# A change to a kernel

A Trainium2 kernel in Tile. Each change is traced through the code before it is run; then its result is given, and at the end why.

## The inputs

From the reference program:

~~~python
kernel_name = 'mk_adj_ffn_d2_adj_256_076f19'
~~~

The reference program's inputs, by name, type and shape:

~~~text
x: float32 [2708, 256]
adj: float32 [2708, 2708]
L0_gnn_weight: float32 [256, 256]
L0_gnn_conv_weight1: float32 [256, 1]
L0_gnn_conv_weight2: float32 [256, 1]
L0_gnn_bias: float32 [256]
L0_ffn_ln1_w: float32 [256]
L0_ffn_ln2_w: float32 [256]
L0_ffn_wq: float32 [256, 256]
L0_ffn_wk: float32 [128, 256]
L0_ffn_wv: float32 [128, 256]
L0_ffn_wo: float32 [256, 256]
L0_ffn_router_w: float32 [8, 256]
L0_ffn_w1: float32 [8, 682, 256]
L0_ffn_w2: float32 [8, 256, 682]
L0_ffn_w3: float32 [8, 682, 256]
L1_gnn_W: float32 [256, 256]
L1_gnn_b: float32 [256]
L1_gnn_S: float32 [512]
L1_ffn_router_w: float32 [8, 256]
L1_ffn_w1: float32 [8, 682, 256]
L1_ffn_w2: float32 [8, 256, 682]
L1_ffn_w3: float32 [8, 682, 256]
~~~

## The kernel

This version passes the check below. Parts that the changes do not touch are left out, as marked.

~~~python
from contextlib import ExitStack
import numpy as np
import concourse.bass as bass
import concourse.tile as tile
from concourse import mybir
from concourse._compat import with_exitstack
from concourse.masks import make_causal_mask, make_identity
F32 = mybir.dt.float32
# ... lines 9 to 14 stand in the diff
C = 256
KC = C // P
NT = (N + P - 1) // P
GW = 512
GROUPS = [(c, min(GW, N - c)) for c in range(0, N, GW)]
NH, NKV, HD = 4, 2, 64
NREP = NH // NKV
# ... lines 22 to 51 stand in the diff
    for i, w in enumerate((w_gnn0, w_gnn1)):
        wt = const.tile([P, KC, C], F32, name=f"wg{i}")
        nc.scalar.dma_start(out=wt, in_=w.rearrange("(k p) c -> p k c", p=P))
        wg.append(wt)
    brow = const.tile([P, 2, C], F32, name="brow")
    nc.scalar.dma_start(out=brow.rearrange("p a c -> p (a c)"), in_=bias_rows.to_broadcast([P, 2 * C]))
    rw = []
    for i, w in enumerate((r0, r1)):
        wt = const.tile([P, KC, NE], F32, name=f"rw{i}")
        nc.scalar.dma_start(out=wt, in_=w.rearrange("(k p) e -> p k e", p=P))
        rw.append(wt)
    ident = const.tile([P, P], F32, name="ident")
    make_identity(nc, ident)
    offdiag = const.tile([P, P], F32, name="offdiag")
    nc.vector.tensor_scalar(offdiag, ident, -1.0, 1.0, ALU.mult, ALU.add)
    mhalf = const.tile([P, 1], F32, name="mhalf")
    nc.gpsimd.memset(mhalf, -0.5)
# ... lines 69 to 74 stand in the diff
        rs = small.tile([P, 1], F32, tag="prs", name="prs")
        nc.gpsimd.tensor_tensor(out=rs[:r], in0=v[:r], in1=mhalf[:r], op=ALU.pow)
        return rs
    def layernorm(dst, src, r):
        st = small.tile([P, nc.vector.BN_STATS_DIM], F32, tag="st", name="st")
        nc.vector.bn_stats(out=st[:r], in_=src)
        mv = small.tile([P, nc.vector.BN_AGGR_DIM], F32, tag="mv", name="mv")
        nc.vector.bn_aggr(out=mv[:r], in_=st[:r])
        rs = power_mhalf(mv[:r, 1:2], r, 1.0, 1e-5)
        nc.vector.tensor_scalar(dst, src, mv[:r, 0:1], rs[:r], ALU.subtract, ALU.mult)
    def rmsnorm(dst, src, r):
        sq = rowp.tile([P, C], F32, tag="sq", name="sq")
        ss = small.tile([P, 1], F32, tag="ss", name="ss")
        nc.vector.scalar_tensor_tensor(sq[:r], src, 1.0, src, ALU.mult, ALU.mult, accum_out=ss[:r])
        rs = power_mhalf(ss[:r], r, 1.0 / C, 1e-6)
        nc.vector.tensor_scalar(dst, src, rs[:r], None, ALU.mult)
    def transpose_row(dst, src, r, psum, weight=None):
        pt = psum.tile([P, KC, P], F32, tag="tr", name="pt")
        for k in range(KC):
            nc.tensor.transpose(pt[:, k, :r], src[:r, k * P:(k + 1) * P], ident[:r, :r])
        if weight is None:
            nc.scalar.copy(dst, pt[:, :, :r])
        else:
# ... lines 98 to 104 stand in the diff
            keep = s.enter_context(tc.tile_pool(name=f"gkeep{layer}", bufs=1))
            adjp = s.enter_context(tc.tile_pool(name=f"adjp{layer}", bufs=3))
            h = keep.tile([P, NT, C], F32, name=f"h{layer}")
            dst_row = keep.tile([P, N], F32, name=f"dst_row{layer}")
            src_col = keep.tile([P, NT], F32, name=f"src_col{layer}")
            def load_adj(t):
                a = adjp.tile([P, N], F32, tag="adj", name=f"adj{layer}_{t}")
                nc.sync.dma_start(out=a[:rows(t)], in_=adj[t * P:t * P + rows(t), :])
                return a
            ahead = [load_adj(t) for t in range(2)]
            with tc.tile_pool(name=f"gprep{layer}", bufs=1) as prep, \
                    tc.tile_pool(name=f"gps{layer}", bufs=2, space=PSUM) as ps:
                xnT = prep.tile([P, KC, N], F32, name="xnT")
                hT = prep.tile([P, KC, N], F32, name="hT")
                vb = prep.tile([P, KC, P], F32, name="vb")
                for k in range(KC):
                    nc.vector.tensor_copy(vb[:, k, :], vec[:, v_dst + k:v_dst + k + 1].to_broadcast([P, P]))
                for t in range(NT):
                    r = rows(t)
                    xn = rowp.tile([P, C], F32, tag="xn", name="xn")
                    layernorm(xn[:r], X[:r, t, :], r)
                    transpose_row(xnT[:, :, t * P:t * P + r], xn, r, ps)
                psc = ps.tile([P, NT], F32, tag="psc", name="psc", bufs=1)
                for c0, wd in GROUPS:
                    for co in range(KC):
                        ph = ps.tile([P, GW], F32, tag="ph", name="ph")
                        for k in range(KC):
                            nc.tensor.matmul(ph[:, :wd], w[:, k, co * P:(co + 1) * P], xnT[:, k, c0:c0 + wd],
                                             start=(k == 0), stop=(k == KC - 1))
                        if layer == 0:
                            nc.scalar.copy(hT[:, co, c0:c0 + wd], ph[:, :wd])
                        else:
                            nc.scalar.activation(hT[:, co, c0:c0 + wd], ph[:, :wd], AF.Identity,
                                                 bias=vec[:, V_B1 + co:V_B1 + co + 1])
                    for t in range(c0 // P, (c0 + wd + P - 1) // P):
                        r = rows(t)
                        pn = ps.tile([P, C], F32, tag="pn", name="pn", bufs=1)
                        for k in range(KC):
                            nc.tensor.matmul(pn[:r], xnT[:, k, t * P:t * P + r], w[:, k, :],
                                             start=(k == 0), stop=(k == KC - 1))
                        if layer == 0:
                            nc.vector.tensor_copy(h[:r, t, :], pn[:r])
                        else:
                            nc.vector.tensor_tensor(h[:r, t, :], pn[:r], brow[:r, 1, :], ALU.add)
                        for k in range(KC):
                            nc.tensor.matmul(psc[:r, t:t + 1], hT[:, k, t * P:t * P + r],
                                             vec[:, v_src + k:v_src + k + 1],
                                             start=(k == 0), stop=(k == KC - 1))
                    pb = ps.tile([P, GW], F32, tag="pb", name="pb", bufs=1)
                    for k in range(KC):
                        nc.tensor.matmul(pb[:, :wd], vb[:, k, :], hT[:, k, c0:c0 + wd],
                                         start=(k == 0), stop=(k == KC - 1))
                    nc.vector.tensor_copy(dst_row[:, c0:c0 + wd], pb[:, :wd])
                nc.vector.tensor_copy(src_col[:, :NT - 1], psc[:, :NT - 1])
                r = rows(NT - 1)
                nc.vector.tensor_copy(src_col[:r, NT - 1:], psc[:r, NT - 1:])
            with tc.tile_pool(name=f"gwork{layer}", bufs=3) as work, \
                    tc.tile_pool(name=f"gpt{layer}", bufs=4) as ptp, \
                    tc.tile_pool(name=f"gps2{layer}", bufs=3, space=PSUM) as ps, \
                    tc.tile_pool(name=f"gpo{layer}", bufs=2, space=PSUM) as pso:
                def softmax_row(t, a):
                    r = rows(t)
                    u = work.tile([P, N], F32, tag="u", name=f"u{layer}_{t}")
                    nc.scalar.activation(u[:r], dst_row[:r], AF.Identity, bias=src_col[:r, t:t + 1])
                    slope = 0.2 if layer == 0 else 0.01
                    nc.vector.scalar_tensor_tensor(u[:r], u[:r], slope, u[:r], ALU.mult, ALU.max)
                    if layer == 1:
                        nc.vector.tensor_scalar(a[:r], a[:r], 0.0, NEG, ALU.is_equal, ALU.mult)
                        nc.vector.tensor_tensor(a[:r, t * P:t * P + r], a[:r, t * P:t * P + r],
                                                offdiag[:r, :r], ALU.mult)
                    nc.vector.tensor_tensor(u[:r], u[:r], a[:r], ALU.add)
                    nm = small.tile([P, 1], F32, tag="nm", name="nm")
                    nc.vector.tensor_reduce(nm[:r], u[:r], AX.X, ALU.max, negate=True)
                    sm = small.tile([P, 1], F32, tag="sm", name="sm")
                    nc.scalar.activation(u[:r], u[:r], AF.Exp, bias=nm[:r], accum_out=sm[:r])
                    ri = small.tile([P, 1], F32, tag="ri", name="ri")
                    nc.vector.reciprocal(ri[:r], sm[:r])
                    if layer == 1:
                        nc.vector.tensor_scalar(ri[:r], ri[:r], -1.0, None, ALU.mult)
                    return u, ri
                def aggregate(t, u):
                    r = rows(t)
                    po = pso.tile([P, C], F32, tag="po", name="po")
                    def product(j0, pT):
                        for j in range(j0, min(j0 + 4, NT)):
                            nc.tensor.matmul(po[:r], pT[:rows(j), j - j0, :r], h[:rows(j), j, :],
                                             start=(j == 0), stop=(j == NT - 1))
                    last = None
                    for b, j0 in enumerate(range(0, NT, 4)):
                        js = range(j0, min(j0 + 4, NT))
                        pt = ps.tile([P, 4, P], F32, tag="pt", name="pt")
                        pT = ptp.tile([P, 4, P], F32, tag="pT", name="pT")
                        for j in js:
                            nc.tensor.transpose(pt[:rows(j), j - j0, :r], u[:r, j * P:j * P + rows(j)],
                                                ident[:r, :r])
                        full = sum(rows(j) == P for j in js)
                        if b % 2:
                            nc.vector.tensor_copy(pT[:, :full, :r], pt[:, :full, :r])
                        else:
                            nc.scalar.copy(pT[:, :full, :r], pt[:, :full, :r])
                        if full < len(js):
                            q = rows(NT - 1)
                            nc.vector.tensor_copy(pT[:q, full, :r], pt[:q, full, :r])
                        if last is not None:
                            product(*last)
                        last = (j0, pT)
                    product(*last)
                    return po
                def finish(t, po, ri):
                    r = rows(t)
                    xt = X[:r, t, :]
                    if layer == 0:
                        nc.vector.scalar_tensor_tensor(xt, po[:r], ri[:r], xt, ALU.mult, ALU.add)
                        nc.gpsimd.tensor_tensor(out=xt, in0=xt, in1=brow[:r, 0, :], op=ALU.add)
                    else:
                        z = rowp.tile([P, C], F32, tag="z", name="z")
                        nc.vector.tensor_scalar(z[:r], po[:r], ri[:r], 88.0, ALU.mult, ALU.min)
                        nc.scalar.activation(z[:r], z[:r], AF.Exp)
                        nc.vector.tensor_scalar(z[:r], z[:r], 1.0, None, ALU.add)
                        nc.vector.reciprocal(z[:r], z[:r])
                        nc.gpsimd.tensor_tensor(out=xt, in0=xt, in1=z[:r], op=ALU.add)
                nxt = softmax_row(0, ahead[0])
                for t in range(NT):
                    cur = nxt
                    if t + 2 < NT:
                        ahead.append(load_adj(t + 2))
                    if t + 1 < NT:
# ... lines 232 to 238 stand in the diff
            kT = ap.tile([HA, NKV, N], F32, name="kT")
            V = ap.tile([P, NT, NKV, HA], F32, name="V")
            wo_sb = ap.tile([HA, NH, C], F32, name="wo_sb")
            nc.vector.memset(wo_sb[0:1], 0.0)
            nc.scalar.dma_start(out=wo_sb[1:HA], in_=wo.rearrange("(h d) c -> d h c", d=HD))
            ones = ap.tile([1, HA], F32, name="ones")
            nc.vector.memset(ones, 1.0)
            cmask = ap.tile([P, P], F32, name="cmask")
            make_causal_mask(nc, cmask, mask_val=NEG)
            cmaskT = ap.tile([P, P], F32, name="cmaskT")
            nc.gpsimd.memset(cmaskT, 0.0)
            nc.gpsimd.affine_select(out=cmaskT, in_=cmaskT, compare_op=ALU.is_ge, fill=NEG, base=0,
                                    pattern=[[1, P]], channel_multiplier=-1)
            nc.vector.memset(qT[:, NT - 1, :, :], 0.0)
            nc.vector.memset(V[:, :, :, 0:1], 1.0)
            with tc.tile_pool(name="af", bufs=2) as af, \
                    tc.tile_pool(name="afp", bufs=1, space=PSUM) as afp, \
                    tc.tile_pool(name="afs", bufs=3, space=PSUM) as afs:
                tb = af.tile([P, NT, 2 * HD], F32, name="tb", bufs=1)
                nc.scalar.dma_start(out=tb, in_=tab.rearrange("p (t d) -> p t d", t=NT))
                wq_sb = af.tile([P, KC, 2 * C], F32, name="wq_sb", bufs=1)
                nc.scalar.dma_start(out=wq_sb, in_=wqkv.rearrange("(k p) d -> p k d", p=P))
                def front(t):
                    r = rows(t)
                    layernorm(XB[:r, t, :], X[:r, t, :], r)
                    hn = rowp.tile([P, C], F32, tag="xn", name="hn")
                    rmsnorm(hn[:r], XB[:r, t, :], r)
                    hT = af.tile([P, KC, P], F32, tag="hT", name="hTt")
                    transpose_row(hT[:, :, :r], hn, r, afp, V_LN1)
                    pq = afp.tile([P, 2 * C], F32, tag="qkv", name="pq")
                    for k in range(KC):
                        nc.tensor.matmul(pq[:r], hT[:, k, :r], wq_sb[:, k, :],
                                         start=(k == 0), stop=(k == KC - 1))
                    nqk = NH + NKV
                    z = pq[:r, :nqk * HD].rearrange("p (h d) -> p h d", d=HD)
                    half = HD // 2
                    def over(a, b):
                        return tb[:r, t, a:b].unsqueeze(1).to_broadcast([r, nqk, b - a])
                    ra = af.tile([P, nqk, HD], F32, tag="ra", name="ra")
                    rb = af.tile([P, nqk, HD], F32, tag="rb", name="rb")
                    nc.vector.tensor_tensor(ra[:r], z, over(0, HD), ALU.mult)
                    nc.vector.tensor_tensor(rb[:r, :, :half], z[:, :, half:], over(HD, HD + half), ALU.mult)
                    nc.vector.tensor_tensor(rb[:r, :, half:], z[:, :, :half], over(HD + half, 2 * HD), ALU.mult)
                    nc.scalar.copy(V[:r, t, :, 1:], pq[:r, nqk * HD:].rearrange("p (h d) -> p h d", d=HD))
                    qk = af.tile([P, nqk, HA], F32, tag="qk", name="qk")
                    nc.gpsimd.memset(qk[:, :NH, 0:1], 0.0)
                    nc.gpsimd.memset(qk[:, NH:, 0:1], 1.0)
                    nc.gpsimd.tensor_tensor(out=qk[:r, :, 1:], in0=ra[:r], in1=rb[:r], op=ALU.add)
                    pqT = afp.tile([HA, NH, P], F32, tag="pqT", name="pqT")
                    for i in range(NH):
                        nc.tensor.transpose(pqT[:, i, :r], qk[:r, i, :], ident[:r, :r])
                    nc.scalar.copy(qT[:, t, :, :r], pqT[:, :, :r])
                    pkT = afp.tile([HA, NKV, P], F32, tag="pkT", name="pkT")
                    for i in range(NKV):
                        nc.tensor.transpose(pkT[:, i, :r], qk[:r, NH + i, :], ident[:r, :r])
                    nc.scalar.copy(kT[:, :, t * P:t * P + r], pkT[:, :, :r])
                def row_max(t):
                    r = rows(t)
                    end = t * P + r
                    chunks = [(c, min(GW, end - c)) for c in range(0, end, GW)]
                    mx = small.tile([P, NH, len(GROUPS)], F32, tag="mx", name="mx")
                    for i in range(NH):
                        for n, (c0, wd) in enumerate(chunks):
# ... lines 302 to 304 left out
                            if c0 + wd == end:
                                d = sc[:r, wd - r:wd]
                                nc.vector.tensor_tensor(d, d, cmask[:r, :r], ALU.add)
                            nc.vector.tensor_reduce(mx[:r, i, n:n + 1], sc[:r, :wd], AX.X, ALU.max)
                    nm = small.tile([P, NH], F32, tag="nmh", name="nmh")
                    nc.vector.tensor_reduce(nm[:r], mx[:r, :, :len(chunks)], AX.X, ALU.max, negate=True)
                    pm = afp.tile([1, NH, P], F32, tag="pm", name="pm")
                    for i in range(NH):
                        nc.tensor.transpose(pm[:, i, :r], nm[:r, i:i + 1], ident[:r, :r])
                    nc.vector.tensor_copy(qT[0:1, t, :, :r], pm[:, :, :r])
                for t in range(NT):
                    front(t)
                    if t:
                        row_max(t - 1)
                row_max(NT - 1)
            with tc.tile_pool(name="ab", bufs=2) as ab, \
                    tc.tile_pool(name="abe", bufs=4) as abe, \
                    tc.tile_pool(name="abs", bufs=3, space=PSUM) as abs_, \
                    tc.tile_pool(name="abo", bufs=2, space=PSUM) as abo, \
                    tc.tile_pool(name="abm", bufs=1, space=PSUM) as abm:
                W2 = NREP * P
                for t0 in range(0, NT, 2):
                    yT = ab.tile([HA, NKV, 2, NREP, P], F32, tag="yT", name="yT")
                    for g in range(NKV):
                        o = abo.tile([HA, 2 * W2], F32, tag="o", name="o")
                        nb = t0 + 2
                        def value(sb, e):
                            nc.tensor.matmul(o, V[:rows(sb), sb, g, :], e[:rows(sb)],
                                             start=(sb == 0), stop=(sb == nb - 1))
                        last = None
                        for sb in range(nb):
                            r = rows(sb)
                            c0 = W2 if sb == t0 + 1 else 0
                            heads = qT[:, t0 + (sb == t0 + 1):t0 + 2, g * NREP:(g + 1) * NREP, :]
                            st = abs_.tile([P, 2 * W2], F32, tag="st", name="stt")
                            nc.tensor.matmul(st[:r, c0:], kT[:, g, sb * P:sb * P + r], heads,
                                             start=True, stop=True)
                            if sb >= t0:
                                d = st[:r, c0:c0 + W2].rearrange("p (h c) -> p h c", h=NREP)
                                nc.vector.tensor_tensor(
                                    d, d, cmaskT[:r].unsqueeze(1).to_broadcast([r, NREP, P]), ALU.add)
                            e = abe.tile([P, 2 * W2], F32, tag="e", name="e")
                            if c0:
                                nc.gpsimd.memset(e[:r, :c0], 0.0)
                            nc.scalar.activation(e[:r, c0:], st[:r, c0:], AF.Exp, scale=1.0 / HD ** 0.5)
                            if last is not None:
                                value(*last)
                            last = (sb, e)
                        value(*last)
                        osb = ab.tile([HA, 2 * W2], F32, tag="osb", name="osb")
                        nc.scalar.copy(osb, o)
                        ri = ab.tile([1, 2 * W2], F32, tag="rio", name="rio")
                        nc.vector.reciprocal(ri, osb[0:1])
                        bc = abm.tile([HA, 2 * W2], F32, tag="bc", name="bc")
                        nc.tensor.matmul(bc, ones, ri, start=True, stop=True)
                        nc.vector.tensor_tensor(yT[:, g].rearrange("d j h c -> d (j h c)"), osb, bc, ALU.mult)
                    for j in range(2):
                        t = t0 + j
                        r = rows(t)
                        pw = abm.tile([P, C], F32, tag="pw", name="pw", bufs=2)
                        for i in range(NH):
                            nc.tensor.matmul(pw[:r], yT[:, i // NREP, j, i % NREP, :r], wo_sb[:, i, :],
# ... lines 367 to 396 stand in the diff
        nc.vector.reciprocal(sm, sm)
        tt(p, p, over(sm), ALU.mult)
        def best(q):
            top = narrow()
            red(top, q, AX.X, ALU.max)
            at = wide()
            tt(at, q, over(top), ALU.is_equal)
            tt(at, at, revb, ALU.mult)
            first = narrow()
            red(first, at, AX.X, ALU.max)
            hot = wide()
            tt(hot, revb, over(first), ALU.is_equal)
            return top, hot
        p1, hot1 = best(p)
        rest = wide()
        nc.vector.scalar_tensor_tensor(rest, hot1, -2.0, p, ALU.mult, ALU.add)
        p2, hot2 = best(rest)
        den = narrow()
# ... lines 415 to 502 stand in the diff
    c, s = np.cos(f), np.sin(f)
    tab = np.concatenate([c, c, -s, s], axis=1).astype(np.float32)
    return np.ascontiguousarray(tab.reshape(NT, P, 2 * HD).transpose(1, 0, 2).reshape(P, -1))
def kernel(**inputs):
    import concourse.bacc as bacc
    from concourse.bass_utils import run_bass_kernel_spmd
    a = {k: np.asarray(v) for k, v in inputs.items()}
    def col(v):
        return v.reshape(KC, P).T
    S = a["L1_gnn_S"]
    arrays = {
        "x": a["x"],
        "adj": a["adj"],
        "vecs": np.concatenate([
            col(a["L0_gnn_conv_weight1"]), col(a["L0_gnn_conv_weight2"]), col(S[:C]), col(S[C:]),
            col(a["L1_gnn_b"]), col(a["L0_ffn_ln1_w"]), col(a["L0_ffn_ln2_w"])], axis=1),
        "bias_rows": np.concatenate([a["L0_gnn_bias"], a["L1_gnn_b"]])[None, :],
        "tab": _rope_table(),
        "w_gnn0": a["L0_gnn_weight"],
        "w_gnn1": a["L1_gnn_W"].T,
        "wqkv": np.concatenate([a["L0_ffn_wq"], a["L0_ffn_wk"], a["L0_ffn_wv"]], axis=0).T,
# ... lines 524 to 527 left out
    for i in range(2):
        for n in ("w1", "w3"):
# ... lines 530 to 533 left out
    args = {k[3:]: nc.dram_tensor(k, v.shape, mybir.dt.from_np(v.dtype), kind="ExternalInput").ap()
            for k, v in arrays.items()}
    out = nc.dram_tensor("out", (N, C), F32, kind="ExternalOutput").ap()
# ... lines 537 to 540 left out
~~~

## The check

Each version is built for the chip and then run in the instruction-level simulator with its race detector on. The run must end, and the outputs must be finite and agree with the reference within bounds. A version can fail by a data race, a semaphore race, a deadlock, NaN or inf, wrong values, a read of memory that it has not written, or a refusal by the build. The simulator fills memory that was never written with NaN and refuses most reads of bytes that still belong to an earlier tile. Tile gives a tile its slot at its first write; tiles of one tag take their slots in the order in which the code first writes them, while other ready work may be reordered; a deadlock over slots is found when the kernel is built.

## Change 1, to the kernel above

~~~diff
--- before.py
+++ after.py
@@ -9,6 +9,8 @@
 AF = mybir.ActivationFunctionType
 ALU = mybir.AluOpType
 AX = mybir.AxisListType
+I32 = mybir.dt.int32
+PE, SP = mybir.EngineType.PE, mybir.EngineType.SP
 PSUM = bass.MemoryType.PSUM
 P = 128
 N = 2708
@@ -22,30 +24,27 @@
 HA = HD + 1
 NE = 8
 HID = 682
-HP = 114
-NHC = (HID + HP - 1) // HP
+NHC = (HID + P - 1) // P
+HH = HID // 2
+CAP = (NT + 1) * P
+ROW = 268
+NS = (2 * N + NE * (P - 1)) // P
 NEG = -1e30
 V_C1, V_C2, V_SS, V_SD, V_B1, V_LN1, V_LN2 = range(0, 14, 2)
 def rows(t):
     return min(P, N - t * P)
 def hid_rows(k):
-    return min(HP, HID - k * HP)
+    return min(P, HID - k * P)
 @with_exitstack
 def adj_ffn_kernel(ctx, tc, x, adj, vecs, bias_rows, tab, w_gnn0, w_gnn1, wqkv, wo,
                    r0, r1, w1_0, w3_0, w2_0, w1_1, w3_1, w2_1, out):
     nc = tc.nc
     const = ctx.enter_context(tc.tile_pool(name="const", bufs=1))
     resid = ctx.enter_context(tc.tile_pool(name="resid", bufs=1))
-    wpool = ctx.enter_context(tc.tile_pool(name="wpool", bufs=2))
     small = ctx.enter_context(tc.tile_pool(name="small", bufs=4))
     rowp = ctx.enter_context(tc.tile_pool(name="rowp", bufs=3))
-    X = resid.tile([P, NT, C], F32, name="X")
-    for a in range(0, NT - 1, 7):
-        nc.sync.dma_start(
-            out=X[:, a:a + 7, :],
-            in_=x[a * P:(a + 7) * P, :].rearrange("(t p) c -> p t c", p=P),
-        )
-    nc.sync.dma_start(out=X[:rows(NT - 1), NT - 1, :], in_=x[(NT - 1) * P:, :])
+    XR = resid.tile([P, NT, ROW], F32, name="XR")
+    nc.gpsimd.memset(XR[:, :, C + 1 + NE:], 0.0)
     vec = const.tile([P, 14], F32, name="vec")
     nc.scalar.dma_start(out=vec, in_=vecs)
     wg = []
@@ -69,6 +68,27 @@
     rev = const.tile([P, NE], F32, name="rev")
     nc.gpsimd.iota(rev, pattern=[[-1, NE]], base=NE, channel_multiplier=0,
                    allow_small_or_imprecise_dtypes=True)
+    def ramp(name, shape, pattern, base=0, mult=0):
+        t = const.tile(shape, F32, name=name)
+        nc.gpsimd.iota(t, pattern=pattern, base=base, channel_multiplier=mult,
+                       allow_small_or_imprecise_dtypes=True)
+        return t
+    pidx = ramp("pidx", [P, 1], [[0, 1]], 0, 1)
+    part = ramp("part", [P, NE], [[CAP, NE]])
+    eidx = ramp("eidx", [P, NE], [[1, NE]])
+    steps = ramp("steps", [P, NT], [[P, NT]])
+    sidx = ramp("sidx", [P, NS], [[1, NS]])
+    upto = ramp("upto", [P, NE, NE], [[1, NE], [-1, NE]])
+    nc.vector.tensor_scalar(upto, upto, 0.0, None, ALU.is_ge)
+    tail = const.tile([P, 1], F32, name="tail")
+    nc.vector.tensor_scalar(tail, pidx, float(rows(NT - 1)), None, ALU.is_lt)
+    allones = const.tile([P, P], F32, name="allones")
+    nc.gpsimd.memset(allones, 1.0)
+    before = ramp("before", [P, P], [[1, P]], 0, -1)
+    nc.vector.tensor_scalar(before, before, 0.0, None, ALU.is_gt)
+    none = const.tile([P, ROW], F32, name="none")
+    nc.gpsimd.memset(none, 0.0)
+    nc.gpsimd.iota(none[:, C:C + 1].bitcast(I32), pattern=[[0, 1]], base=N, channel_multiplier=1)
     def power_mhalf(src, r, mul, eps):
         v = small.tile([P, 1], F32, tag="pv", name="pv")
         nc.vector.tensor_scalar(v[:r], src, mul, eps, ALU.mult, ALU.add)
@@ -98,7 +118,17 @@
             for k in range(KC):
                 nc.scalar.activation(dst[:, k, :], pt[:, k, :r], AF.Copy,
                                      scale=vec[:, weight + k:weight + k + 1])
-    def gnn(layer):
+    def whole(a, b):
+        for t in range(0, NT - 1, 7):
+            yield a[:, t:t + 7, :], b[t * P:(t + 7) * P, :].rearrange("(t p) c -> p t c", p=P)
+        yield a[:rows(NT - 1), NT - 1, :], b[(NT - 1) * P:N, :]
+    def load_x(pool, src, layer):
+        X = pool.tile([P, NT, C], F32, name=f"X{layer}")
+        nc.gpsimd.memset(X[:, NT - 1, :], 0.0)
+        for a, b in whole(X, src):
+            nc.sync.dma_start(out=a, in_=b)
+        return X
+    def gnn(X, layer):
         v_src, v_dst = ((V_C1, V_C2), (V_SS, V_SD))[layer]
         w = wg[layer]
         with ExitStack() as s:
@@ -232,7 +262,7 @@
                         nxt = softmax_row(t + 1, ahead[t + 1])
                     po = aggregate(t, cur[0])
                     finish(t, po, cur[1])
-    def attention(XB):
+    def attention(X, XB):
         with ExitStack() as s:
             ap = s.enter_context(tc.tile_pool(name="attn", bufs=1))
             qT = ap.tile([HA, NT, NH, P], F32, name="qT")
@@ -367,30 +397,19 @@
                                              start=(i == 0), stop=(i == NH - 1))
                         nc.vector.tensor_tensor(XB[:r, t, :], pw[:r], XB[:r, t, :], ALU.add)
                         nc.gpsimd.tensor_tensor(out=X[:r, t, :], in0=X[:r, t, :], in1=XB[:r, t, :], op=ALU.add)
-    def load_expert(w1, w3, w2, e):
-        a = wpool.tile([P, KC, HID], F32, tag="w1", name="w1s")
-        nc.sync.dma_start(out=a, in_=w1[:, e, :].rearrange("(k p) h -> p k h", p=P))
-        b = wpool.tile([P, KC, HID], F32, tag="w3", name="w3s")
-        nc.sync.dma_start(out=b, in_=w3[:, e, :].rearrange("(k p) h -> p k h", p=P))
-        c = wpool.tile([HP, NHC, C], F32, tag="w2", name="w2s")
-        cut = (NHC - 1) * HP
-        nc.sync.dma_start(out=c[:, :NHC - 1, :], in_=w2[e, :cut, :].rearrange("(k p) c -> p k c", p=HP))
-        nc.sync.dma_start(out=c[:HID - cut, NHC - 1, :], in_=w2[e, cut:, :])
-        return a, b, c
-    def gates(pool, G, lg, r, t0, nt):
+    def gates(pool, lg):
         def wide():
-            return pool.tile([P, nt, NE], F32, tag=f"wide{nt}", name="gw", bufs=8)[:r]
+            return pool.tile([P, NT, NE], F32, tag="wide", name="gw", bufs=10)
         def narrow():
-            return pool.tile([P, nt], F32, tag=f"narrow{nt}", name="gn", bufs=8)[:r]
+            return pool.tile([P, NT], F32, tag="narrow", name="gn", bufs=8)
         def over(a):
-            return a.unsqueeze(2).to_broadcast([r, nt, NE])
+            return a.unsqueeze(2).to_broadcast([P, NT, NE])
         tt, red = nc.vector.tensor_tensor, nc.vector.tensor_reduce
-        revb = rev[:r].unsqueeze(1).to_broadcast([r, nt, NE])
-        l = lg[:r, t0:t0 + nt, :]
+        revb = rev.unsqueeze(1).to_broadcast([P, NT, NE])
         m = narrow()
-        red(m, l, AX.X, ALU.max)
+        red(m, lg, AX.X, ALU.max)
         p = wide()
-        tt(p, l, over(m), ALU.subtract)
+        tt(p, lg, over(m), ALU.subtract)
         nc.scalar.activation(p, p, AF.Exp)
         sm = narrow()
         red(sm, p, AX.X, ALU.add)
@@ -415,88 +434,224 @@
         tt(den, p1, p2, ALU.add)
         nc.vector.tensor_scalar(den, den, 1e-9, None, ALU.add)
         nc.vector.reciprocal(den, den)
-        tt(hot1, hot1, hot2, ALU.add)
-        tt(hot1, hot1, p, ALU.mult)
-        tt(G[:r, t0:t0 + nt, :], hot1, over(den), ALU.mult)
-    def experts(layer, XB, weights, first):
+        g = wide()
+        tt(g, hot1, hot2, ALU.add)
+        tt(g, g, p, ALU.mult)
+        tt(g, g, over(den), ALU.mult)
+        for hot in (hot1, hot2):
+            nc.vector.tensor_scalar(hot[:, NT - 1, :], hot[:, NT - 1, :], tail, None, ALU.mult)
+        return g, hot1, hot2
+    def places(pool, ps, xr, hot1, hot2):
+        tt, red = nc.vector.tensor_tensor, nc.vector.tensor_reduce
+        hot = pool.tile([P, NT, NE], F32, name="hot")
+        tt(hot, hot1, hot2, ALU.add)
+        flat = hot.rearrange("p t e -> p (t e)")
+        pr = ps.tile([P, NT, NE], F32, tag="pr", name="pr", bufs=1)
+        nc.tensor.matmul(pr.rearrange("p t e -> p (t e)"), before, flat, start=True, stop=True)
+        pc = ps.tile([P, NT, NE], F32, tag="pc", name="pc", bufs=1)
+        nc.tensor.matmul(pc.rearrange("p t e -> p (t e)"), allones, flat, start=True, stop=True)
+        run = pool.tile([P, NT, NE], F32, tag="run", name="run", bufs=2)
+        nc.vector.tensor_copy(run, pc)
+        step = 1
+        while step < NT:
+            nxt = pool.tile([P, NT, NE], F32, tag="run", name="run", bufs=2)
+            nc.vector.tensor_copy(nxt[:, :step], run[:, :step])
+            tt(nxt[:, step:], run[:, step:], run[:, :NT - step], ALU.add)
+            run = nxt
+            step *= 2
+        rank = pool.tile([P, NT, NE], F32, name="rank")
+        tt(rank, pr, part.unsqueeze(1).to_broadcast([P, NT, NE]), ALU.add)
+        tt(rank[:, 1:], rank[:, 1:], run[:, :NT - 1], ALU.add)
+        pos = []
+        for i, h in enumerate((hot1, hot2)):
+            tt(h, h, rank, ALU.mult)
+            pf = pool.tile([P, NT], F32, name=f"pf{i}")
+            red(pf, h, AX.X, ALU.add)
+            pi = pool.tile([P, NT], I32, name=f"pi{i}")
+            nc.vector.tensor_copy(pi, pf)
+            pos.append(pi)
+        return pos, run[:, NT - 1, :]
+    def slots(keep, pool, cnt):
+        tt, red = nc.vector.tensor_tensor, nc.vector.tensor_reduce
+        def tile3(a, b, name):
+            return pool.tile([P, a, b], F32, tag=name, name=name)
+        full = tile3(NE, NT, "full")
+        tt(full, cnt.unsqueeze(2).to_broadcast([P, NE, NT]),
+           steps.unsqueeze(1).to_broadcast([P, NE, NT]), ALU.is_gt)
+        nb = pool.tile([P, NE], F32, name="nb")
+        red(nb, full, AX.X, ALU.add)
+        lower = tile3(NE, NE, "lower")
+        tt(lower, nb.unsqueeze(1).to_broadcast([P, NE, NE]), upto, ALU.mult)
+        incl = pool.tile([P, NE], F32, name="incl")
+        red(incl, lower, AX.X, ALU.add)
+        past = tile3(NS, NE - 1, "past")
+        tt(past, incl[:, :NE - 1].unsqueeze(1).to_broadcast([P, NS, NE - 1]),
+           sidx.unsqueeze(2).to_broadcast([P, NS, NE - 1]), ALU.is_le)
+        ex = pool.tile([P, NS], F32, name="ex")
+        red(ex, past, AX.X, ALU.add)
+        tt(past, past, nb[:, :NE - 1].unsqueeze(1).to_broadcast([P, NS, NE - 1]), ALU.mult)
+        j = pool.tile([P, NS], F32, name="jrow")
+        red(j, past, AX.X, ALU.add)
+        tt(j, sidx, j, ALU.subtract)
+        own = keep.tile([P, NS, NE], F32, name="own")
+        tt(own, ex.unsqueeze(2).to_broadcast([P, NS, NE]),
+           eidx.unsqueeze(1).to_broadcast([P, NS, NE]), ALU.is_equal)
+        end = pool.tile([P, 1], F32, name="end")
+        nc.vector.tensor_scalar(end, cnt[:, NE - 1:], float((NE - 1) * CAP), None, ALU.add)
+        nc.vector.tensor_scalar(j, j, float(P), None, ALU.mult)
+        row = pool.tile([P, NS], F32, name="rowf")
+        nc.vector.scalar_tensor_tensor(row, ex, float(CAP), j, ALU.mult, ALU.add)
+        nc.vector.tensor_scalar(row, row, end, None, ALU.min)
+        tab = keep.tile([P, 2, NS], I32, name="stab")
+        nc.vector.tensor_copy(tab[:, 0, :], ex)
+        nc.vector.tensor_copy(tab[:, 1, :], row)
+        return tab, own
+    def fill(pool, cnt, xs):
+        at = pool.tile([P, NE], F32, name="at")
+        nc.vector.tensor_tensor(at, cnt, part, ALU.add)
+        nc.vector.tensor_scalar(at, at, pidx, None, ALU.add)
+        ai = pool.tile([P, NE], I32, name="ai")
+        nc.vector.tensor_copy(ai, at)
+        for e in range(NE):
+            nc.gpsimd.indirect_dma_start(
+                out=xs[:, :], out_offset=bass.IndirectOffsetOnAxis(ap=ai[:, e:e + 1], axis=0),
+                in_=none, in_offset=None)
+    def experts(layer, XB, w1, w3, w2, xs, acc):
         with ExitStack() as s:
-            fp = s.enter_context(tc.tile_pool(name=f"ffn{layer}", bufs=1))
-            flatT = fp.tile([P, KC, N], F32, name=f"flatT{layer}")
-            G = fp.tile([P, NT, NE], F32, name=f"G{layer}")
-            lg = fp.tile([P, NT, NE], F32, name=f"lg{layer}")
-            hp = s.enter_context(tc.tile_pool(name=f"hh{layer}", bufs=2))
-            sp = s.enter_context(tc.tile_pool(name=f"sil{layer}", bufs=3))
-            with tc.tile_pool(name=f"fps{layer}", bufs=3, space=PSUM) as ps:
+            keep = s.enter_context(tc.tile_pool(name=f"ekeep{layer}", bufs=1))
+            w1s = keep.tile([P, NE, KC, HID], F32, name="w1s")
+            w3s = keep.tile([P, NE, KC, HID], F32, name="w3s")
+            w2s = keep.tile([P, NE, NHC, C], F32, name="w2s")
+            cut = (NHC - 1) * P
+            for e in range(NE):
+                nc.sync.dma_start(out=w1s[:, e], in_=w1[:, e, :].rearrange("(k p) h -> p k h", p=P))
+                nc.sync.dma_start(out=w3s[:, e], in_=w3[:, e, :].rearrange("(k p) h -> p k h", p=P))
+                nc.sync.dma_start(out=w2s[:, e, :NHC - 1, :],
+                                  in_=w2[e, :cut, :].rearrange("(k p) c -> p k c", p=P))
+                nc.sync.dma_start(out=w2s[:HID - cut, e, NHC - 1, :], in_=w2[e, cut:, :])
+            with tc.tile_pool(name=f"route{layer}", bufs=1) as rp, \
+                    tc.tile_pool(name=f"fps{layer}", bufs=2, space=PSUM) as ps:
+                xr = XR
+                nc.gpsimd.iota(xr[:, :, C:C + 1].bitcast(I32), pattern=[[P, NT], [0, 1]], base=0,
+                               channel_multiplier=1)
                 pg = ps.tile([P, NT, NE], F32, tag="pg", name="pg", bufs=1)
                 for t in range(NT):
+                    if layer == 0:
+                        rmsnorm(xr[:, t, :C], XB[:, t, :], P)
+                    xT = rowp.tile([P, KC, P], F32, tag="xT", name="xT")
+                    transpose_row(xT, xr[:, t, :], P, ps, V_LN2 if layer == 0 else None)
+                    for k in range(KC):
+                        nc.tensor.matmul(pg[:, t, :], xT[:, k, :], rw[layer][:, k, :],
+                                         start=(k == 0), stop=(k == KC - 1))
+                lg = rp.tile([P, NT, NE], F32, name="lg")
+                nc.vector.tensor_copy(lg, pg)
+                g, hot1, hot2 = gates(rp, lg)
+                nc.vector.tensor_copy(xr[:, :, C + 1:C + 1 + NE], g)
+                pos, cnt = places(rp, ps, xr, hot1, hot2)
+                for t in range(NT):
                     r = rows(t)
-                    xn = rowp.tile([P, C], F32, tag="xn", name="xn")
-                    if layer == 0:
-                        rmsnorm(xn[:r], XB[:r, t, :], r)
-                    else:
-                        layernorm(xn[:r], X[:r, t, :], r)
-                    transpose_row(flatT[:, :, t * P:t * P + r], xn, r, ps, V_LN2 if layer == 0 else None)
-                    for k in range(KC):
-                        nc.tensor.matmul(pg[:r, t, :], flatT[:, k, t * P:t * P + r], rw[layer][:, k, :],
-                                         start=(k == 0), stop=(k == KC - 1))
-                r = rows(NT - 1)
-                nc.vector.tensor_copy(lg[:, :NT - 1, :], pg[:, :NT - 1, :])
-                nc.vector.tensor_copy(lg[:r, NT - 1, :], pg[:r, NT - 1, :])
-            with tc.tile_pool(name=f"gate{layer}", bufs=1) as gp:
-                gates(gp, G, lg, P, 0, NT - 1)
-                gates(gp, G, lg, rows(NT - 1), NT - 1, 1)
-            with tc.tile_pool(name=f"fpu{layer}", bufs=2, space=PSUM) as pu, \
-                    tc.tile_pool(name=f"fpy{layer}", bufs=3, space=PSUM) as py:
-                def up(e, w, c0, wd):
-                    hh = hp.tile([HP, NHC, GW], F32, tag="hh", name="hh")
-                    for k in range(NHC):
-                        q = hid_rows(k)
-                        pp = []
-                        for wi in w[:2]:
-                            p = pu.tile([P, GW], F32, tag=f"p{len(pp)}", name="pup")
-                            for c in range(KC):
-                                nc.tensor.matmul(p[:q, :wd], wi[:, c, k * HP:k * HP + q],
-                                                 flatT[:, c, c0:c0 + wd],
-                                                 start=(c == 0), stop=(c == KC - 1))
-                            pp.append(p)
-                        sl = sp.tile([HP, GW], F32, tag="sl", name="sl")
-                        nc.scalar.activation(sl[:q, :wd], pp[0][:q, :wd], AF.Silu)
-                        nc.vector.tensor_tensor(hh[:q, k, :wd], sl[:q, :wd], pp[1][:q, :wd], ALU.mult)
-                    return hh
-                def down(e, w, c0, wd, hh):
-                    for t in range(c0 // P, (c0 + wd + P - 1) // P):
-                        r = rows(t)
-                        y = py.tile([P, C], F32, tag="y", name="y")
-                        a = t * P - c0
-                        for k in range(NHC):
-                            q = hid_rows(k)
-                            nc.tensor.matmul(y[:r], hh[:q, k, a:a + r], w[2][:q, k, :],
-                                             start=(k == 0), stop=(k == NHC - 1))
-                        xt = X[:r, t, :]
-                        nc.vector.scalar_tensor_tensor(xt, y[:r], G[:r, t, e:e + 1], xt, ALU.mult, ALU.add)
-                        if layer == 1 and e == NE - 1:
-                            nc.sync.dma_start(out=out[t * P:t * P + r, :], in_=xt)
-                last, nxt = None, first
-                for e in range(NE):
-                    w = nxt
-                    for n, (c0, wd) in enumerate(GROUPS):
-                        hh = up(e, w, c0, wd)
-                        if last is not None:
-                            down(*last)
-                        last = (e, w, c0, wd, hh)
-                        if n == 1 and e + 1 < NE:
-                            nxt = load_expert(*weights, e + 1)
-                down(*last)
-    wts0, wts1 = (w1_0, w3_0, w2_0), (w1_1, w3_1, w2_1)
-    gnn(0)
-    with tc.tile_pool(name="xb", bufs=1) as xbp:
-        XB = xbp.tile([P, NT, C], F32, name="XB")
-        first = load_expert(*wts0, 0)
-        attention(XB)
-        experts(0, XB, wts0, first)
-    gnn(1)
-    first = load_expert(*wts1, 0)
-    experts(1, None, wts1, first)
+                    for p in pos:
+                        nc.gpsimd.indirect_dma_start(
+                            out=xs[:, :], out_offset=bass.IndirectOffsetOnAxis(ap=p[:r, t:t + 1], axis=0),
+                            in_=xr[:r, t, :], in_offset=None)
+                fill(rp, cnt, xs)
+                tab, own = slots(keep, rp, cnt)
+            with tc.tile_pool(name=f"slot{layer}", bufs=2) as sp, \
+                    tc.tile_pool(name=f"fpu{layer}", bufs=2, space=PSUM) as pu, \
+                    tc.tile_pool(name=f"fpt{layer}", bufs=1, space=PSUM) as pt_:
+                def fetch(k):
+                    row = nc.values_load(tab[0:1, 1, k:k + 1], engines=[SP], min_val=0,
+                                         max_val=NE * CAP - P,
+                                         skip_runtime_bounds_check_because="the table is clamped")
+                    xt = sp.tile([P, ROW], F32, tag="xt", name="xt", bufs=4)
+                    nc.sync.dma_start(out=xt, in_=xs[bass.ds(row, P), :])
+                    return xt
+                def front(k, xt):
+                    gk = sp.tile([P, 1], F32, tag="gk", name="gk", bufs=4)
+                    gj = sp.tile([P, NE], F32, tag="gj", name="gj")
+                    nc.vector.scalar_tensor_tensor(gj, own[:, k, :], 1.0, xt[:, C + 1:C + 1 + NE],
+                                                   ALU.mult, ALU.mult, accum_out=gk)
+                    xT = sp.tile([P, KC, P], F32, tag="xT", name="xTs")
+                    transpose_row(xT, xt, P, pt_, V_LN2 if layer == 0 else None)
+                    return xT, gk, xt[:, C:C + 1].bitcast(I32)
+                def up(h, w, xT, hid):
+                    a, b = h * HH, (h + 1) * HH
+                    pp = []
+                    for i, wi in enumerate((w1s, w3s)):
+                        p = pu.tile([P, HH], F32, tag=f"p{i}", name="pup")
+                        for c in range(KC):
+                            nc.tensor.matmul(p, xT[:, c, :], wi[:, bass.ds(w, 1), c, a:b],
+                                             start=(c == 0), stop=(c == KC - 1))
+                        pp.append(p)
+                    sl = sp.tile([P, HH], F32, tag="sl", name="sl")
+                    nc.scalar.activation(sl, pp[0], AF.Silu)
+                    nc.vector.tensor_tensor(hid[:, a:b], sl, pp[1], ALU.mult)
+                def turn(hid):
+                    hT = sp.tile([P, NHC, P], F32, tag="hT", name="hT")
+                    for g in range(2):
+                        pt = pt_.tile([P, 3, P], F32, tag="ph", name="ph", bufs=2)
+                        for i in range(3):
+                            n = 3 * g + i
+                            nc.tensor.transpose(pt[:hid_rows(n), i, :], hid[:, n * P:n * P + hid_rows(n)], ident)
+                        copy = nc.scalar.copy if g else nc.vector.tensor_copy
+                        if g:
+                            nc.scalar.copy(hT[:, 3:5, :], pt[:, 0:2, :])
+                            nc.scalar.copy(hT[:HID - cut, 5, :], pt[:HID - cut, 2, :])
+                        else:
+                            nc.vector.tensor_copy(hT[:, 0:3, :], pt)
+                    return hT
+                def down(w, hT, gk, idx):
+                    y = pt_.tile([P, C], F32, tag="y", name="y")
+                    for n in range(NHC):
+                        q = hid_rows(n)
+                        nc.tensor.matmul(y, hT[:q, n, :], w2s[:q, bass.ds(w, 1), n, :],
+                                         start=(n == 0), stop=(n == NHC - 1))
+                    ys = sp.tile([P, C], F32, tag="ys", name="ys", bufs=3)
+                    nc.vector.tensor_scalar(ys, y, gk, None, ALU.mult)
+                    nc.gpsimd.indirect_dma_start(
+                        out=acc[:, :], out_offset=bass.IndirectOffsetOnAxis(ap=idx, axis=0),
+                        in_=ys, in_offset=None, compute_op=ALU.add)
+                xt = [fetch(k) for k in range(2)]
+                nxt = front(0, xt[0])
+                last = None
+                for k in range(NS):
+                    if k + 2 < NS:
+                        xt.append(fetch(k + 2))
+                    w = nc.values_load(tab[0:1, 0, k:k + 1], engines=[PE], min_val=0, max_val=NE - 1,
+                                       skip_runtime_bounds_check_because="the table is clamped")
+                    xT, gk, idx = nxt
+                    hid = sp.tile([P, HID], F32, tag="hid", name="hid")
+                    up(0, w, xT, hid)
+                    hT = turn(last[1]) if last is not None else None
+                    up(1, w, xT, hid)
+                    if k + 1 < NS:
+                        nxt = front(k + 1, xt[k + 1])
+                    if last is not None:
+                        down(last[0], hT, *last[2:])
+                    last = (w, hid, gk, idx)
+                hT = turn(last[1])
+                down(last[0], hT, *last[2:])
+    dram = ctx.enter_context(tc.tile_pool(name="dram", bufs=1, space=bass.MemoryType.DRAM))
+    xs = [dram.tile([NE * CAP, ROW], F32, name=f"xs{i}") for i in range(2)]
+    acc = [dram.tile([N + P, C], F32, name=f"acc{i}") for i in range(2)]
+    with tc.tile_pool(name="x0", bufs=1) as xp:
+        X = load_x(xp, x, 0)
+        gnn(X, 0)
+        nc.gpsimd.memset(XR[:, NT - 1, :], 0.0)
+        attention(X, XR[:, :, :C])
+        for a, b in whole(X, acc[0]):
+            nc.sync.dma_start(out=b, in_=a)
+    experts(0, XR[:, :, :C], w1_0, w3_0, w2_0, xs[0], acc[0])
+    with tc.tile_pool(name="x1", bufs=1) as xp:
+        X = load_x(xp, acc[0], 1)
+        gnn(X, 1)
+        for a, b in whole(X, acc[1]):
+            nc.sync.dma_start(out=b, in_=a)
+        for t in range(NT):
+            layernorm(XR[:, t, :C], X[:, t, :], P)
+    experts(1, None, w1_1, w3_1, w2_1, xs[1], acc[1])
+    nc.sync.dma_start(out=out.rearrange("n c -> (n c)").rearrange("(p f) -> p f", p=P),
+                      in_=acc[1][:N, :].rearrange("n c -> (n c)").rearrange("(p f) -> p f", p=P))
 def _rope_table():
     inv = 1.0 / 10000.0 ** (np.arange(0, HD, 2, dtype=np.float32) / HD)
     f = np.outer(np.arange(NT * P, dtype=np.float32), inv).astype(np.float32)
~~~

### Trace

1. The hunks in order.
- Constants: `NHC` = 6 with 128-row chunks (last 42), `HH` = 341, `CAP` = 23·128 = 2944, `ROW` = 268, `NS` = (5416+1016)//128 = 50; `NT` = 22, last tile 20 rows.
- `wpool` and resident `X` go; `XR` [P,22,268] comes, with columns 265: zeroed.
- New constants: `pidx`, `part`, `eidx`, `steps`, `sidx`, `upto`, `tail`, `allones`, `before`, `none`.
- `whole` and `load_x`; `gnn` and `attention` take `X`.
- `gates` runs over all tiles; tag `wide` has bufs 10, tag `narrow` bufs 8.
- `places`, `slots`, `fill`: routing tables and scatters into DRAM `xs`.
- `experts`: all weights resident, a 50-slot loop, accumulating scatter into DRAM `acc`.
- Driver: pools `x0` and `x1`, the stores to `acc`, the final DRAM copy to `out`.

2. Does SBUF hold during `experts`? Bytes per partition:
- `w1s` and `w3s`: 43648 each. `w2s`: 49152. Sum 136448.
- `own` 1600, `stab` about 416, `XR` 23584.
- `const`: wg 4096, brow 2048, four [P,P] tiles 2048, `none` 1088, small ones about 1200; about 10.5 KB.
- `rowp`: tags sq, xn, z, xT at 3×1024 each, 12288. `small` about 2 KB.
- Running total about 187 KB.
- `route`: wide 7040, narrow 768, lg/hot/rank/run/full 4224, past 1408, the rest about 2 KB; 15.5 KB. Total about 202.5 KB.
- `slot`: xt 4352, gk and gj 200, xT 2048, hid 5504, sl 2752, hT 6144, ys 3072; 24072. Total about 211,000.

The Trainium skill, "SBUF — State Buffer", gives about 208 KiB usable, so the slot phase needs an exact sum, with 32-byte padding.
- keep: 136448+1600+416 = 138464. XR: 23584. rowp: 12288.
- const: vec 64, wg 4096, brow 2048, rw 128, ident and offdiag 1024, mhalf 32, rev 32, pidx 32, part 32, eidx 32, steps 96, sidx 224, upto 256, tail 32, allones 512, before 512, none 1088 = 10240.
- small: pv, prs, st, mv, ss, nm, sm, ri, nmh at 128 each, mx 384 = 1536.
- slot: 4352+128+64+2048+5504+2752+6144+3072 = 24064.
- Total 210,176, under the limit by about 2.7 KB.

The gnn phase grows only by `XR` less the old `wpool` (about 34 KB), so it shrinks.

3. PSUM banks. `fps`: pg 1, tr 2, pr 1, pc 1 = 5. Slot phase: p0 2, p1 2, tr 1, ph 2 (1536 bytes each), y 1 = 8, exactly full. Matmul widths 341, 176 and 256 fit one bank. `pg[:, t, :]` groups close one after the other, so a later `start` clears only bits of finished groups.

4. Slot deadlocks?
- `wide` allocations: p, at, hot1, rest, at, hot2, g = 7 ≤ 10. `narrow`: m, sm, top, first, top, first, den = 7 ≤ 8.
- `run`: each tile reads only the one before; two slots suffice. Steps 1, 2, 4, 8, 16 cover 22 tiles.
- `xt`, bufs 4: in trip k, `fetch(k+2)` is issued while xt[k-1] waits for `down` (through `idx`), with xt[k] and xt[k+1] live. That is four live tiles; xt[k-2] was released by `down` in trip k-1.
- `gk`: k-1, k, k+1 live, bufs 4. `xT`: k+1 is written after both `up` of k. `hid`: k and k-1. `hT`: one or two. All fit.

5. Unwritten reads in tile 21, partitions 20 to 127?
- `nc.gpsimd.memset(XR[:, NT - 1, :], 0.0)` precedes `attention`, which writes only `[:r]`; `rmsnorm` on zeros gives 0·(1e-6)^-0.5 = 0.
- In layer 1, `load_x` zeroes `X[:, NT - 1, :]`, and `layernorm` with eps 1e-5 gives 0.
- Column 256 comes from the iota, 257:265 from `g`, 265: from the memsets.
- `tail` zeroes `hot1` and `hot2` on those partitions, and the scatter takes `[:r]` only.

6. Destination rows. `before[p,i]` = i−p > 0, so `pr` counts earlier partitions of the same tile. `run[t-1]` counts earlier tiles, and `part` adds e·2944. Each (token, expert) pair gets a distinct row e·2944+rank, so no index repeats within or across DMAs. `hot` is formed before `tt(h, h, rank, ...)` overwrites `hot1` and `hot2`. The maximum is about 23,552, exact in fp32.

7. Are fetched rows of `xs` written? `fill` writes rows e·2944+cnt+p for p below 128. With cnt ≤ 2708 the top is 2835 < 2944.
- `nb` = ceil(cnt/128), and `upto[i,j]` = (i ≥ j) makes `incl` an inclusive prefix.
- Example with nb = 6 for all experts: s=0 gives ex 0, j 0. s=6 gives ex 1, j 0, row 2944. s=47 gives ex 7, j 5.
- s=48 gives j=6, row 7·2944+768 > `end`, so it is clamped to `end` = 7·2944+cnt, which is pure filler. An exact multiple of 128 gives row = `end` as well.
- A real block ends at ceil(cnt/128)·128 ≤ cnt+127, which is covered.
- The sum of nb is at most 50 = `NS`. `end` ≤ 23,316 < `max_val` 23,424.

8. The accumulating scatter. Real rows carry the token index t·128+p as int32 bits, moved by DMA only. The transposes read columns below 256. Filler rows carry N+q, with q the partition of `none`, distinct within a block and ≤ 2835 < N+P. The Trainium skill, "DMA: Bandwidth & Descriptors", requires unique indices in one scatter; a token appears once per expert, so this holds. It also warns that two accumulates on the same bytes need a wait. `acc` and `xs` are pool tiles named whole as `acc[:, :]` and `xs[:, :]`, so Tile sees write-after-write and read-after-write on them and orders them.

9. Who writes `acc[N:N+P]` before the accumulate reads it? `whole` stores rows 0 to 2707 only (`b[(NT - 1) * P:N, :]`). No line writes rows 2708 to 2835. With `compute_op=ALU.add` the DMA reads its destination. Any expert whose count is not a multiple of 128 has a block with filler rows, and 5416 is not a multiple of 128, so at least one such block is certain on every input. Those adds read never-written DRAM, which holds NaN, and NaN + 0 stays NaN. It does not spread: `load_x(xp, acc[0], 1)` reads rows below N, and the output copy reads `acc[1][:N, :]`. Whether the read alone is refused for a DRAM tile, the Trainium skill does not say. The stated refusal concerns bytes of an earlier tile, and `acc` has fresh bytes. The stated effect for unwritten memory is a NaN fill, and here it is confined to discarded rows.

10. Arithmetic. `gk` sums `own`·gates of the row, which is the slot expert's gate, and 0 for filler. `V_LN2` scaling is applied after the transpose in both the router and the experts. `turn` chunks 0 to 4 are full; chunk 5 is `hid[:, 640:682]`, 42 rows, and only `[:42]` is copied and multiplied. `w2s[:q]` matches the loaded 42 rows. `acc` starts as X, so the residual equals the old in-place sum.

11. Legality. `bass.ds(w, 1)` sits on the moving operand in both matmuls, with `w` loaded on PE; `row` is loaded on SP, which issues the fetch. Indirect and accumulating DMAs are on GpSimd, with no PSUM operand there. VectorE takes one PSUM input each time. The output size 2708·256 = 128·5416 divides evenly. Register use for 50 loads per engine cannot be counted from the printed lines.

12. Weighing. No race, deadlock or wrong value was found, and space fits narrowly. The one certain irregularity is the accumulate onto unwritten rows `acc[2708:]`, which would fail as an unwritten read if that read were checked. A build refusal over registers or space ranks second. The riskiest access is that scatter, and `acc[1][:N, :]` together with the `:N` bound in `whole` keeps its NaN out of the results. The forecast is a pass, with moderate confidence.

Verdict before the run: it passes the check (chance of passing: 57 in 100).

### Result

The version passed the check.

## Why change 1 passed

A near version read memory that it had not written, or went out of bounds:

~~~text
RuntimeError: Attempt to read data for sbuf tensor XR_67 (id: 6) accessed memory that's partially uninitialized
~~~

From that version to this one (the hunks that bear on the fault; 10 others are left out):

~~~diff
--- before.py
+++ after.py
@@ -45,4 +45,5 @@
     rowp = ctx.enter_context(tc.tile_pool(name="rowp", bufs=3))
     XR = resid.tile([P, NT, ROW], F32, name="XR")
+    nc.gpsimd.memset(XR[:, :, C + 1 + NE:], 0.0)
     vec = const.tile([P, 14], F32, name="vec")
     nc.scalar.dma_start(out=vec, in_=vecs)
~~~

A routed row has `ROW = 268` columns, but only `C + 1 + NE` = 265 carry data: 0:256 from the norms, 256 from the iota, 257:265 from `g`. The scatter into `xs` reads `in_=xr[:r, t, :]`, all 268 columns.

Columns 265 to 267 of tiles 0 to 20 have one writer, `nc.gpsimd.memset(XR[:, :, C + 1 + NE:], 0.0)`. The other memset, `XR[:, NT - 1, :]`, covers tile 21 only.

The near version lacks the first memset and stopped with "sbuf tensor XR_67 (id: 6) accessed memory that's partially uninitialized". The message names no instruction. The reader is likely the scatter at t = 0, since the norms and transposes read only columns below 256. The deciding rule comes from the message: an SBUF read by a DMA such as this scatter is refused when part of its range was never written, even if nothing uses those values. No compute reads these three columns later, so harm on a chip is unlikely (not run).

The passing version still accumulates onto `acc` rows 2708 to 2835, which no line writes beforehand. The simulator let that through, and later reads of `acc` stop at `N`. That settles nothing about the chip.

The trace in hindsight. The forecast was right. Step 5 decided it with "265: from the memsets", though under the heading of tile 21 and without naming the full-width scatter; step 12 ranked another access riskiest.

Step 2, "grows only by `XR`", is false: new constants add 2816 bytes and tag `xT` 3072, 29,472 in all, still below `wpool`. Step 9, "The stated refusal concerns bytes of an earlier tile", is incomplete: the check also lists unwritten reads, and the near run shows one refused in SBUF.

Step 9's harmlessness and step 8's ordering of `xs` and `acc` rested on guesses about simulator and builder. The pass settles both for the simulator; it also shows that registers and SBUF space sufficed, though it does not confirm the 210,176-byte total itself.

To carry over. When a change packs several fields into a padded SBUF row and a DMA moves the whole row, list a writer for every column range, padding included, for every tile index the DMA reads.
